# A change to a kernel

A Trainium2 kernel in raw Bass. Each change is traced through the code before it is run; then its result is given, and at the end why.

## The inputs

From the reference program:

~~~python
kernel_name = 'mk_decoder_preln_d1_seqx_r8_9f3df1'
~~~

The reference program's inputs, by name, type and shape:

~~~text
x: float32 [16, 64, 512]
ctx_4096: float32 [16, 64, 512]
L0_attn_Wq: float32 [4096, 512]
L0_attn_bq: float32 [4096]
L0_attn_Wk: float32 [1024, 512]
L0_attn_bk: float32 [1024]
L0_attn_Wv: float32 [1024, 512]
L0_attn_bv: float32 [1024]
L0_attn_Wo: float32 [512, 4096]
L0_attn_M: float32 [8, 128, 128]
L0_attn_z: float32 [8, 128]
L0_xattn_Wq: float32 [512, 4096]
L0_xattn_Wk: float32 [512, 512]
L0_xattn_Wv: float32 [512, 512]
L0_xattn_Wo: float32 [4096, 512]
L0_ffn_router_weight: float32 [64, 512]
L0_ffn_router_bias: float32 [64]
L0_ffn_expert_bias: float32 [64, 512]
~~~

## The kernel

This version passes the check below. Parts that the changes do not touch are left out, as marked.

~~~python
import concourse.bass as bass
from concourse import mybir
from contextlib import ExitStack
def decoder_layer(
    nc: bass.Bass,
    x_in: bass.AP,
    ctx_in: bass.AP,
    attn_Wq: bass.AP,
    attn_bq: bass.AP,
    attn_Wo: bass.AP,
    attn_M: bass.AP,
    attn_z: bass.AP,
# ... lines 13 to 20 left out
):
# ... lines 22 to 25 left out
    AX = mybir.AxisListType.X
    P = 128
    B, S, D = x_in.shape
    NT = B * S // P
# ... lines 30 to 32 left out
    H = attn_Wq.shape[0] // P
    MH = attn_M.shape[0]
    GREP = H // MH
    KV = x_Wk.shape[1] // P
    GH = H // KV
    NE = router_w.shape[0]
# ... lines 39 to 41 left out
    assert (NT, KC, H, MH, KV, GH, NE) == (8, 4, 32, 8, 4, 8, 64)
# ... lines 43 to 53 left out
    keys_dram = nc.dram_tensor("keys_dram", (KV, 2, P, NTOK), F, kind="Internal").ap()
    vals_dram = nc.dram_tensor("vals_dram", (2, NTOK, KV * P), F, kind="Internal").ap()
    q_dram = nc.dram_tensor("q_dram", (KV, NT, P, GH // 2, 2 * P), F, kind="Internal").ap()
    ctx = ExitStack()
    with ctx:
# ... lines 59 to 105 left out
        oT = sb("oT", [P, 2, GH, P], R)
        k_ring = sb("k_ring", [P, 4, 2, P])
        v_ring = sb("v_ring", [P, 2, 2, 2, P], R)
        m1 = sb("m1", [P, HALF])
# ... lines 110 to 112 left out
        bank = [ctx.enter_context(nc.psum_tensor(f"bank{i}", [P, 512], F)) for i in range(8)]
# ... lines 114 to 116 left out
        wo = regA[:, :, :].rearrange("p a (h n) -> p a h n", h=GH)
# ... lines 118 to 121 left out
        q_ring = qbuf[:, 2048:4096].rearrange("p (r j b h s) -> p r j b h s", r=2, j=GH // 2, b=2, h=2)
# ... lines 123 to 150 left out
        wo_raw = raw16[:, :].rearrange("p (h n) -> p h n", h=GH)
# ... lines 152 to 177 left out
        top = wq_flat[:, 15 * NE:16 * NE].rearrange("p (r w n) -> p r w n", r=2, w=4)
        last_meanvar, last_vareps, last_rstd = top[:, 1, 1, 4:6], top[:, 1, 1, 6:7], top[:, 1, 1, 7:8]
# ... lines 180 to 193 left out
        tr_used = sem("tr_used")
        mm_done = sem("mm_done")
        mm_act = sem("mm_act")
# ... lines 197 to 226 left out
        t_lo = sem("t_lo")
        wo_hi = sem("wo_hi")
        wo_lo = sem("wo_lo")
# ... lines 230 to 232 left out
        q_done = sem("q_done")
        q_copied = sem("q_copied")
        q_summed = sem("q_summed")
# ... lines 236 to 261 left out
        e_max_ready = sem("e_max_ready")
# ... lines 263 to 281 left out
        tr_order += [(kind, m) for m in range(EARLY, MH) for kind in ("mem", "wo")]
        tr_order += [("latent", t) for t in range(NT)]
# ... lines 284 to 290 left out
        mm_order += [("vlat", t) for t in range(NT)]
        def tr(kind, i):
            return tr_order.index((kind, i))
        def mm(kind, i):
            return mm_order.index((kind, i))
        def mm_act_count(k):
            return sum(kind != "query" for kind, _ in mm_order[:k + 1])
        def mm_dve_count(k):
            return sum(kind in ("query", "memwo") for kind, _ in mm_order[:k + 1])
        def tr_bank(k):
            kind, i = tr_order[k]
            if kind in ("mem", "wo"):
                return bank[(5, 6)[kind == "wo"]] if i < EARLY else bank[kind == "wo"]
            if kind in ("ctx", "latent"):
                return bank[i % 2]
            return bank[(kind, i) == ("x", 0) or (kind == "wqa" and i < NT - 1)]
        def mm_bank(k):
# ... lines 308 to 313 stand in the diff
        FOLD_BUFFER = (2, 0, 1, 2, 0, 1, 0, 1)
        def fold_raw(m):
            r = FOLD_BUFFER[m]
            return woa_third if r == 2 else woa_raw[:, r, :, :, :]
        def x_rows(t):
            if t == 2:
# ... lines 320 to 335 left out
        KPAIRS = KV // 2
        PAIRS = KPAIRS + KV * GH // 2
        LEAD = KPAIRS + 4
        def pair_of(g, t):
            return 4 * g + LEAD + (t + 1) // 2
# ... lines 341 to 344 left out
        def follows(p, n):
            return not isinstance(p, int) or p >= n
        def kv_count(slot, n):
            return 16 * len([j for j in range(n) if j % 3 == slot])
# ... lines 349 to 352 left out
        def _(sp):
# ... lines 354 to 380 left out
            for m in range(1, MH):
                if m < 3:
                    sp.wait_ge(tr_done, tr("ctx", 4 * m - 1) + 1)
# ... lines 384 to 386 left out
            sp.wait_ge(tr_done, tr("mem", EARLY - 1) + 1)
            sp.dma_start(mem[:, :, :], mem_heads[:, MH // 2:MH, :]).then_inc(mem_loaded, 16)
            sp.wait_ge(tr_done, tr("wo", MH - 1) + 1)
            load_wkv(0, 1)
            sp.dma_start(wo_raw, wo_rows[:, 0:GH, :]).then_inc(wo_loaded, 16)
            def load_pair(p):
                sp.wait_ge(form_lo, 4 * p if follows(p, 3) else 4)
                sp.dma_start(wq_raw[:, :, :], wq_rows[:, :, bass.ds((p - KPAIRS) * (2 * P), 2 * P)])\
                  .then_inc(wq_loaded, 16)
            def store_keys(p):
                for f in range(2):
                    sp.wait_ge(q_summed, 7 * p + (4, 7)[f])
                    sp.dma_start(keys_dram[2 * p:2 * p + 2, 1, :, f * HALF:(f + 1) * HALF].rearrange("h d n -> d h n"),
                                 k_stage[:, f, :, :]).then_inc(q_stored[f], 16)
            def store_pair(g, j, p):
                for f in range(2):
                    sp.wait_ge(q_summed, 7 * p + (4, 7)[f])
# ... lines 404 to 422 left out
            for p in range(LEAD):
# ... lines 424 to 437 left out
            sp.wait_ge(q_stored[0], 16 * LEAD)
            def step(g, t, last, first_step=False):
# ... lines 440 to 454 left out
                if t == 1 and not last:
                    sp.wait_ge(wo_lo, 8 * g + 8)
                    sp.dma_start(wo_raw, wo_rows[:, bass.ds(8 * g + 8, GH), :]).then_inc(wo_loaded, 16)
                if first_step:
                    load_pair(LEAD + 2)
                if has_pair(g, t):
                    p = pair_of(g, t)
                    if t % 2 == 0:
                        store_pair(g + (LEAD - KPAIRS + t // 2) // 4, (t // 2) % 4, p)
                    elif has_pair(g, t + 4):
# ... lines 465 to 482 left out
            for t in range(1, NT):
                step(KV - 1, t, True)
                if t >= 4:
                    store(t - 4)
                if t == 1:
                    sp.wait_ge(wo_lo, KV * GH)
# ... lines 489 to 499 left out
        def _(pool):
# ... lines 501 to 513 left out
            for m in range(MH):
# ... lines 515 to 519 left out
                if 2 <= m < MH - 2:
                    pool.wait_ge(tr_done, tr("wo", m - 2) + 1)
# ... lines 522 to 544 left out
            def scale_expert(e):
                if e >= 2:
                    pool.wait_ge(out_written[e % 2], 16 * (e // 2))
                pool.wait_ge(e_sum_ready, e + 1)
                nc.gpsimd.tensor_tensor(e_out_of(e), e_xn_of(e), top[:, e % 2, 2, 2:3].broadcast_to([P, D]),
                                        ALU.mult).then_inc(e_weighted, 1)
                pool.wait_ge(e_weighted, e + 1)
# ... lines 552 to 558 stand in the diff
                    .then_inc(wo_lo, 1)
            for t in range(1, NT):
                if t >= 3:
                    scale_expert(t - 3)
                if t >= 2:
                    root(NT + t)
                if t < NT - 1:
                    v_low(KV - 1, t + 1)
# ... lines 567 to 570 left out
        def _(pe):
            pe.wait_ge(consts_set, 3)
            def tr_free(k):
                last = max([j for j in range(k) if tr_bank(j) is tr_bank(k)], default=None)
                if last is not None:
                    pe.wait_ge(tr_used, last + 1)
            def mm_free(k):
                last = max([j for j in range(k) if mm_bank(j) is mm_bank(k)], default=None)
                if last is not None:
                    pe.wait_ge(mm_act, mm_act_count(last))
# ... lines 581 to 588 left out
            def product(k, left, right):
# ... lines 590 to 594 left out
                last.then_inc(mm_done, 1)
            def context_transposes(i, tiles=None):
                pe.wait_ge(ctx_loaded[i], 16)
                for t in tiles or (2 * i, 2 * i + 1):
                    transpose_rows(tr("ctx", t), ctx_raw[:, t, :])
# ... lines 600 to 602 left out
                        lambda b, c: srcT(b, c, half * HALF, HALF))
            def values(k, wkv, srcT, t):
                product(k, lambda a, c: srcT(a, c, t * P, P),
                        lambda b, c: wkv(b, 0)[:, c, :])
            def spin(count):
                for i in range(count):
# ... lines 609 to 620 stand in the diff
                for i, (a, b) in enumerate(PARTS):
                    if i == early:
                        pe.wait_ge(wkv_lo, c + 1)
                    if i == 2 * early:
                        pe.wait_ge(tr_used, tr("ctx", t) + 1)
                    last = nc.tensor.matmul(mm_bank(mm("vctx", t))[:, :], ctxT[:, a, c, t * P:(t + 1) * P],
                                            wkv1(b, 0)[:, c, :], start=c == 0 and i == 0,
                                            stop=c == KC - 1 and i == 2)
                if c == KC - 1:
                    last.then_inc(mm_done, 1)
            for t in range(2, NT):
                pe.wait_ge(tr_used, tr("ctx", t) + 1)
                values(mm("vctx", t), wkv1, ctx_cols, t)
                if t < 4:
                    context_transposes(t)
            def memory_wq(m):
                if m % 2 == 0:
                    pe.wait_ge(wqa_loaded[m // 2], 16)
                transpose_rows(tr("wqa", m), wqa_raw[:, m, :])
            def x_transposes(t):
                pe.wait_ge(xn_ready, t + 1)
                transpose_rows(tr("x", t), x_rows(t))
            def memory_transposes(m):
                k = tr("mem", m)
# ... lines 645 to 648 left out
            def wo_transposes(m):
                k = tr("wo", m)
# ... lines 651 to 656 left out
            def memory_weights(m):
                k = mm("memwo", m)
                mm_free(k)
                pe.wait_ge(tr_used, tr("wo", m) + 1)
# ... lines 661 to 663 left out
                last.then_inc(mm_done, 1)
            x_transposes(0)
            pe.wait_ge(wkv_lo, 2 * KC)
            for i in range(NT):
# ... lines 668 to 678 left out
                keys(mm("kctx", i), wkv1, ctx_cols, i // KV, i % KV)
            def memory_query(i):
                tile, quad = divmod(i, 2)
                pe.wait_ge(tr_used, tr("wqa", MH - 1 if i else 3) + 1)
                product(mm("query", i),
# ... lines 684 to 712 left out
            def memory_output(s):
                t, quad = divmod(s, 2)
                pe.wait_ge(sig_lo, s + 1)
                if s < 2:
                    pe.wait_ge(mm_dve, mm_dve_count(mm("memwo", (EARLY, MH)[s] - 1)))
# ... lines 718 to 727 left out
            def latent_transposes(t):
                pe.wait_ge(xn_ready, NT + t + 1)
                transpose_rows(tr("latent", t), xn[:, t % 2, :])
            for i in range(2 * NT + 4):
                memory_step(i)
            pe.wait_ge(wkv_lo, 3 * KC)
            for t in range(4):
                values(mm("vlat", t), wkv2, xn_cols, t)
                if t in (0, 2):
# ... lines 737 to 742 stand in the diff
                    last = nc.tensor.matmul(k_bank[:, :], forms[:, p[1], a, i, c, :], right(b)[:, c, :],
                                            start=j == 0, stop=j == 5)
                last.then_inc(q_done, 1)
            X, Y, Z = bank[2], bank[3], bank[6]
            def product_1(p):
                pe.wait_ge(form_lo, 4 * p[0] + 1)
                if follows(p[0], 1):
                    pe.wait_ge(q_summed, 7 * p[0] - 4)
                pair_product(p, X, A11, lambda b: x_block(0, 0, b))
            def product_6(p):
                pe.wait_ge(form_lo, 4 * p[0] + 4)
                if follows(p[0], 1):
                    pe.wait_ge(q_summed, 7 * p[0] - 1)
                pair_product(p, Y, S2, lambda b: t_block(T2, b))
            def product_2(p):
                if follows(p[0], 1):
                    pe.wait_ge(q_summed, 7 * p[0])
                pair_product(p, Z, A12, lambda b: x_block(1, 0, b))
            def product_7(p):
# ... lines 762 to 770 stand in the diff
                pair_product(p, Z, S4, lambda b: x_block(1, 1, b))
            pe.wait_ge(mm_act, mm_act_count(mm("vlat", 6)))
            for p in range(LEAD + 1):
# ... lines 774 to 780 stand in the diff
                if p == LEAD:
                    break
                product_2(pair)
                if p == 0:
                    pe.wait_ge(t_lo, 2)
                product_7(pair)
# ... lines 787 to 793 left out
            def project(g, t, release, heads=range(GH)):
# ... lines 795 to 798 left out
                for h in heads:
                    if t == 0:
                        pe.wait_ge(wo_lo, 8 * g + h + 1)
                    for i, (a, b) in enumerate(PARTS):
                        last = nc.tensor.matmul(bank[7][:, :], oT[:, a, h, :], wo[:, b, h, :],
                                                start=h == 0 and i == 0, stop=h == GH - 1 and i == 2)
                    if release and h < GH - 1:
                        last.then_inc(wo_used, 1)
                    if h == GH - 1:
# ... lines 808 to 818 left out
            def router_transposes():
                pe.wait_ge(expert_loaded, 64)
                pe.wait_ge(q_summed, 7 * PAIRS)
# ... lines 822 to 825 left out
            def last_transposes():
                e = NT - 1
                pe.wait_ge(e_xnT_ready, e)
                for half in range(2):
                    pe.wait_ge(proj_added, 8 * (KV - 1) + e + 2 + half)
# ... lines 831 to 835 left out
            def expert_transposes(e):
                if e == NT - 2:
                    pe.wait_ge(proj_added, 8 * (KV - 1) + e + 2)
# ... lines 839 to 883 left out
                    return
                for a in range(2):
                    last = nc.tensor.matmul(bank[2][:, :], e_wT[:, e % 2, :], e_both[:, a, :],
                                            start=a == 0, stop=a == 1)
                last.then_inc(mix_done, 1)
            def step(g, t, last_group, first_step=False):
# ... lines 890 to 895 stand in the diff
                    pe.wait_ge(q_loaded[t % 2], 16 * (4 * g + (t + 1) // 2))
                pe.wait_ge(k_loaded[t % 4], 16 * (2 * g + t // 4 + 1))
                for bb in range(2):
                    if not first_step:
                        pe.wait_ge(pT_lo, 2 * n - 1 + bb)
                    for p in range(4):
# ... lines 902 to 912 left out
                elif pair:
                    product_4(pair)
                divided = not pair and not (last_group and t >= 2)
                front = range(GH - 2) if divided else range(GH)
                if last_group and t == 2:
# ... lines 918 to 923 left out
                if last_group and t >= 2:
                    expert_transposes(t - 2)
                if last_group and t >= 3:
# ... lines 927 to 933 left out
                if last_group and t >= 2:
                    expert_logits(t - 2)
                if last_group and t >= 3:
# ... lines 937 to 940 left out
                elif pair:
                    product_5(pair)
                    product_3(pair)
                elif divided:
                    if t == 0:
                        project(g - 1, 7, True, range(GH - 2, GH))
                    else:
                        project(g, t - 1, False, range(GH - 2, GH))
# ... lines 949 to 967 left out
            for t in range(1, NT):
                step(KV - 1, t, True)
            expert_transposes(NT - 2)
            project_first(KV - 1, NT - 1)
            expert_logits(NT - 2)
            pe.wait_ge(oT_lo, 2 * KV * NT + 2)
            project(KV - 1, NT - 1, False, range(2, 5))
            expert_weights(NT - 3)
            project(KV - 1, NT - 1, False, range(5, GH))
            expert_mix(NT - 3)
            expert_weights(NT - 2)
# ... lines 979 to 984 stand in the diff
        def _(act):
            def high(dst, src):
                return nc.scalar.copy(dst, src)
            def raw_pair(p, head):
                return raw_weights(p)[:, :, head * P:(head + 1) * P]
            def form_dst(slot, a, i):
                return forms[:, slot, a, i:i + 2, :, :].rearrange("p i c n -> p (i c) n")
            def direct_high(p, slot):
                if follows(p, 2):
                    act.wait_ge(wq_loaded, 16 * p)
                    act.wait_ge(q_done, 7 * p - 7)
                high(form_dst(slot, 0, A11), raw_pair(p, 0)).then_inc(form_hi, 1)
            def scale_keys(p):
                if p == 0:
                    act.wait_ge(wq_loaded, 16)
                else:
# ... lines 1001 to 1013 stand in the diff
                    act.wait_ge(q_summed, 7 * p - 5)
                nc.scalar.copy(m1[:, :], bank[2][:, :]).then_inc(q_copied, 1)
            def keep_first(p):
                act.wait_ge(q_summed, 7 * p + 4)
                nc.scalar.copy(q_ring[:, 0, p - KPAIRS, :, :, :], q_stage[:, 0, 0:2, :, :]).then_inc(q_kept, 1)
            def v_high(g, t):
# ... lines 1020 to 1023 left out
            def tr_high(k, dst, src=None):
                act.wait_ge(tr_done, k + 1)
                high(dst, tr_bank(k)[:, :] if src is None else src).then_inc(tr_hi, 1)
# ... lines 1027 to 1035 left out
            def ctx_high(t):
                tr_high(tr("ctx", t), ctxT[:, 0, :, t * P:(t + 1) * P], blocks(tr("ctx", t)))
            def save_kv(k, n, dst, key=False):
                act.wait_ge(mm_done, k + 1)
                if n >= 3:
                    act.wait_ge(kv_written[n % 3], 16 * (n // 3))
                if key:
                    nc.scalar.mul(kv_slots[n % 3], mm_bank(k)[:, :], SCALE).then_inc(mm_act, 1)
                else:
                    nc.scalar.copy(kv_slots[n % 3], mm_bank(k)[:, :]).then_inc(mm_act, 1)
                act.wait_ge(mm_act, mm_act_count(k))
                act.dma_start(dst, kv_slots[n % 3]).then_inc(kv_written[n % 3], 16)
            def save_key(k, n, s, i):
                g, half = i % KV, i // KV
                save_kv(k, n, keys_dram[g, s, :, half * HALF:(half + 1) * HALF], True)
            def save_value(t):
                save_kv(mm("vctx", t), t, vals_dram[0, t * P:(t + 1) * P, :])
# ... lines 1053 to 1073 left out
            def memory_wq(m):
                tr_high(tr("wqa", m), wqaT(0, m // 4)[:, m % 4, :, :], blocks(tr("wqa", m)))
            def x_high(t):
                tr_high(tr("x", t), xn_tile(0, t), half_blocks(tr("x", t)))
            def memory_rows(m):
                tr_high(tr("mem", m), memT[:, 0, :], tr_bank(tr("mem", m))[:, 0:P])
                tr_high(tr("wo", m), wofT[:, 0, :], tr_bank(tr("wo", m))[:, :])
            def memory_weights(m):
                k = mm("memwo", m)
                act.wait_ge(mm_done, k + 1)
                high(memwo[:, 0, m, :], mm_bank(k)[:, :]).then_inc(mm_act, 1)
            x_high(0)
            for i in range(NT):
# ... lines 1087 to 1100 left out
                save_key(mm("kctx", i), NT + i, 0, i)
            def latent_high(t):
                tr_high(tr("latent", t), xn_tile(0, t), half_blocks(tr("latent", t)))
            def memory_step(i):
# ... lines 1105 to 1108 left out
                if i < 2 * NT:
                    act.wait_ge(mm_dve, mm_dve_count(mm("query", i)))
# ... lines 1111 to 1138 left out
                if output_in(i) and i < 2 * NT:
                    latent_high(output_in(i) - 1)
                if i == 2 * NT + 2:
                    latent_high(output_in(i - 1) - 1)
            def save_latent_values(t):
                save_kv(mm("vlat", t), 16 + t, vals_dram[1, t * P:(t + 1) * P, :])
# ... lines 1145 to 1151 stand in the diff
                if t == 0:
                    act.wait_ge(wkv_lo, 3 * KC)
                    scale_keys(0)
                    direct_high(0, 0)
                if t == 2:
                    scale_keys(1)
                if t == 3:
                    summed_high(0, 0)
                    direct_high(1, 1)
# ... lines 1161 to 1174 stand in the diff
                    act.wait_ge(y_done, NT)
                    act.wait_ge(wo_loaded, 16)
                if KPAIRS <= p < LEAD:
                    for h in range(2 * (p - KPAIRS), 2 * (p - KPAIRS) + 2):
                        wo_high(0, h)
                if p == LEAD - 1:
                    v_high(0, 0)
                if KPAIRS <= p < LEAD:
                    keep_first(p)
                if p < LEAD:
# ... lines 1185 to 1191 left out
            def save_last_xn():
                e = NT - 1
                act.wait_ge(logits_done, e - 1)
                for half in range(2):
                    act.wait_ge(e_tr_done, e + half + 1)
                    nc.scalar.copy(e_xnT[:, e % 2, 2 * half:2 * half + 2, :],
                                   bank[6 - half][:, 0:2 * P].rearrange("p (k n) -> p k n", k=2))\
                        .then_inc(e_xnT_ready, 1)
            def scale_rows(e):
# ... lines 1201 to 1205 left out
                nc.scalar.activation(e_out_of(e), resid[:, e, :], ACT.Identity, bias=top[:, e % 2, 2, 4:5],
                                     scale=top[:, e % 2, 2, 3:4]).then_inc(e_scaled, 1)
# ... lines 1208 to 1216 left out
            def expert_exp(e):
                act.wait_ge(e_max_ready, e + 1)
                nc.scalar.activation(small[:, e % 2, 1, :], small[:, e % 2, 0, :], ACT.Exp,
                                     bias=top[:, e % 2, 1, 0:1], accum_out=top[:, e % 2, 2, 0:1])\
                    .then_inc(e_exp_done, 1)
            def step(g, t, last_group, first_step=False):
                n = 8 * g + t
                pair = pair_of(g, t) if has_pair(g, t) else None
                slot = (LEAD + (t + 1) // 2 + 1) % 2
# ... lines 1226 to 1234 left out
                if t % 2 and pair is not None:
                    copy_1(pair)
                if not (last_group and t == 7):
# ... lines 1238 to 1240 left out
                if first_step or t % 2 and has_pair(g, t + 2):
                    summed_high(pair + 1, slot)
                if t == 0 and not first_step:
                    act.wait_ge(wo_loaded, 16 * g + 16)
                    for h in range(4 if pair is not None else 2):
                        act.wait_ge(wo_used, (GH - 1) * (g - 1) + h + 1)
                        wo_high(g, h)
                if last_group and t == 2:
                    expert_high()
                if last_group and t >= 2:
                    save_expert_xn(t - 2)
                if last_group and t >= 3:
# ... lines 1253 to 1258 left out
                if t == 0 and not first_step and pair is None:
# ... lines 1260 to 1262 left out
                if last_group and t == NT - 1:
                    for part in range(2):
                        heads = slice(part * GH // 2, (part + 1) * GH // 2)
                        for bb in range(2):
# ... lines 1267 to 1269 left out
                            high(oT[:, 0, heads, bb * S:(bb + 1) * S],
                                 bank[4 + bb][:, :].rearrange("p (h s) -> p h s", h=GH)[:, heads, :])\
                                .then_inc(oT_hi, 1)
                else:
                    for bb in range(2):
                        act.wait_ge(pv_done, 2 * n + bb + 1)
                        high(oT[:, 0, :, bb * S:(bb + 1) * S],
                             bank[4 + bb][:, :].rearrange("p (h s) -> p h s", h=GH)).then_inc(oT_hi, 1)
                if t == 0 and not first_step:
                    if pair is not None:
                        act.wait_ge(proj_done, 8 * g)
                    for h in range(4 if pair is not None else 5, GH):
                        wo_high(g, h)
                if t % 2 == 0 and has_pair(g, t + 3):
                    direct_high(pair + 2, (slot + 1) % 2)
                if last_group and 2 <= t < NT - 1:
# ... lines 1286 to 1292 left out
                step(2, t, False)
            step(3, 0, False)
            for t in range(1, NT):
                step(KV - 1, t, True)
            save_expert_xn(NT - 2)
            expert_exp(NT - 3)
# ... lines 1299 to 1306 stand in the diff
        @block.vector
        def _(dve):
            steps = [0]
            def settled(ins):
                steps[0] += 1
                ins.then_inc(dve_step, 1)
                dve.wait_ge(dve_step, steps[0])
# ... lines 1314 to 1319 left out
            def tr_low(k, dst, src, high):
                dve.wait_ge(tr_hi, k + 1)
                low(dst, src, high).then_inc(tr_used, 1)
            def moments(src, meanvar=meanvar, vareps=vareps):
                settled(nc.vector.bn_stats(stats[:, :], src))
                settled(nc.vector.bn_aggr(meanvar[:, :], stats[:, :]))
                nc.vector.tensor_scalar(vareps[:, :], meanvar[:, 1:2], LN_EPS, None, ALU.add)\
                    .then_inc(var_ready, 1)
            def scaled(k, src, dst, done):
                dve.wait_ge(rstd_ready, k + 1)
                nc.vector.tensor_scalar(dst, src, meanvar[:, 0:1], rstd[:, 0:1],
                                        ALU.subtract, ALU.mult).then_inc(done, 1)
# ... lines 1332 to 1338 left out
            for t in range(NT):
# ... lines 1340 to 1342 left out
                tr_low(tr("ctx", t), ctxT[:, 1, :, cols], blocks(tr("ctx", t)), ctxT[:, 0, :, cols])
                if t < 2:
                    wkv_low(0, wkv1, 0, 0, ((1,), (2, 3))[t])
            def x_moments(r):
# ... lines 1347 to 1350 left out
                settled(last)
                for t in range(4 * r, 4 * r + 4):
                    last = nc.vector.bn_aggr(x_meanvar[:, t, :], x_stats[:, t, :])
                settled(last)
                nc.vector.tensor_scalar(x_vareps[:, 4 * r:4 * r + 4], x_meanvar[:, 4 * r:4 * r + 4, 1], LN_EPS, None,
                                        ALU.add).then_inc(var_ready, 1)
            def norm_x(t):
                dve.wait_ge(rstd_ready, t // 4 + 1)
                if t >= 6:
                    dve.wait_ge(tr_done, tr("x", t % 2) + 1)
                nc.vector.tensor_scalar(x_rows(t), resid[:, t, :], x_meanvar[:, t, 0:1], x_rstd[:, t:t + 1],
                                        ALU.subtract, ALU.mult).then_inc(xn_ready, 1)
# ... lines 1363 to 1366 left out
            def memory_wq(m):
                tr_low(tr("wqa", m), wqaT(1, m // 4)[:, m % 4, :, :], blocks(tr("wqa", m)),
                       wqaT(0, m // 4)[:, m % 4, :, :])
            def memory_rows(m):
                tr_low(tr("mem", m), memT[:, 1, :], tr_bank(tr("mem", m))[:, 0:P], memT[:, 0, :])
                tr_low(tr("wo", m), wofT[:, 1, :], tr_bank(tr("wo", m))[:, :], wofT[:, 0, :])
            def memory_weights(m):
                k = mm("memwo", m)
                dve.wait_ge(mm_act, mm_act_count(k))
# ... lines 1376 to 1379 left out
            for i in range(NT):
                if i == 0:
                    x_low(tr("x", 0), 0)
                if i + 1 < NT:
                    x_low(tr("x", i + 1), i + 1)
# ... lines 1385 to 1394 left out
            def memory_step(i):
                quad = i % 2
                if i < 2 * NT:
                    k = mm("query", i)
                    dve.wait_ge(mm_done, k + 1)
# ... lines 1400 to 1404 left out
                if 1 <= i <= 2 * NT:
# ... lines 1406 to 1412 left out
                    for j in range(4):
                        head = slice(j * P, (j + 1) * P)
                        last = nc.vector.scalar_tensor_tensor(out=kvout[:, head], in0=sig[:, s % 3, head],
                                                              scalar=1.0, in1=z_all[:, 4 * (s % 2) + j, :],
                                                              op0=ALU.mult, op1=ALU.mult,
# ... lines 1418 to 1420 left out
                    settled(nc.vector.tensor_scalar(r, r, DEN_EPS, None, ALU.add))
# ... lines 1422 to 1441 left out
            def add_memory(t):
# ... lines 1443 to 1446 left out
                if t >= 2:
                    dve.wait_ge(tr_done, tr("latent", t - 2) + 1)
# ... lines 1449 to 1451 left out
            for i in range(2 * NT + 4):
# ... lines 1453 to 1458 left out
                if output_in(i) and i < 2 * NT:
                    x_low(tr("latent", output_in(i) - 1), output_in(i) - 1)
                if i == 2 * NT + 2:
                    x_low(tr("latent", output_in(i - 1) - 1), output_in(i - 1) - 1)
                if output_in(i) is not None and i != 2 * NT - 1:
# ... lines 1464 to 1472 left out
            def t_low(r):
                dve.wait_ge(t_hi, r + 1)
                k = (T2, 3, T4, T1)[r]
                low(t_block(k, 1), sums[:, (1, 2, 3, 0)[r], :, :], t_block(k, 0)).then_inc(t_lo, 1)
            def form_dst(slot, a, i):
                return forms[:, slot, a, i:i + 2, :, :].rearrange("p i c n -> p (i c) n")
# ... lines 1479 to 1491 stand in the diff
                return q_stage[:, half, :, head, :] if follows(p, KPAIRS) else k_stage[:, half, head, :]
            def in_order(p, rows):
                return rows[:, :].rearrange("p (b s) -> p b s", b=8) if follows(p, KPAIRS) else rows[:, :]
            def sum_u2(p):
                dve.wait_ge(q_done, 7 * p + 2)
                dve.wait_ge(q_copied, p + 1)
                if follows(p, 1):
                    dve.wait_ge(q_summed, 7 * p)
                sum_into(u2[:, :], m1[:, :], bank[3][:, :])
            def sum_11(p):
                dve.wait_ge(q_done, 7 * p + 3)
                if not follows(p, 1):
                    dve.wait_ge(t_lo, 2)
                if follows(p, 1):
                    dve.wait_ge(q_stored[0], 16 * p)
                if follows(p, KPAIRS + 1) and not follows(p, LEAD + 1):
                    dve.wait_ge(q_kept, p - KPAIRS)
# ... lines 1509 to 1515 stand in the diff
                dve.wait_ge(q_summed, 7 * p + 3)
                sum_into(staged(p, 0, 1), in_order(p, u3), in_order(p, bank[6]))
            def sum_22(p):
                dve.wait_ge(q_done, 7 * p + 6)
                if not follows(p, 1):
                    dve.wait_ge(t_lo, 3)
                if follows(p, 1):
# ... lines 1523 to 1526 left out
            def sum_12(p):
                dve.wait_ge(q_done, 7 * p + 7)
                dve.wait_ge(q_summed, 7 * p + 6)
# ... lines 1530 to 1533 left out
            def wo_low(g, h):
                dve.wait_ge(wo_hi, 8 * g + h + 1)
                low(wo[:, 1, h, :], wo_raw[:, h, :], wo[:, 0, h, :]).then_inc(wo_lo, 1)
            x_low(tr("latent", NT - 2), NT - 2)
            dve.wait_ge(tr_used, tr("latent", NT // 2 - 1) + 1)
# ... lines 1539 to 1541 left out
            x_low(tr("latent", NT - 1), NT - 1)
            dve.wait_ge(tr_used, len(tr_order))
            block_sum(1, 1, 1)
            block_sum(2, 0, 1)
            dve.wait_ge(t_summed, 4)
            block_difference(0, 2, 0)
            summed_low(0, 0)
            direct_low(1, 1)
            block_difference(2, 1, 2)
            dve.wait_ge(t_summed, 6)
            block_difference(1, 1, 0)
# ... lines 1553 to 1575 stand in the diff
                        wo_low(0, 2 * (p - KPAIRS))
                    sum_12(p)
                    if p >= KPAIRS:
                        wo_low(0, 2 * (p - KPAIRS) + 1)
                if p == LEAD - 1:
                    v_low(0, 0)
            nc.vector.tensor_copy(stats[:, 0:1], meanvar[:, 0:1]).then_inc(proj_added, 1)
# ... lines 1583 to 1586 left out
            def expert_moments(e):
                dve.wait_ge(proj_added, 8 * (KV - 1) + e + 2)
# ... lines 1589 to 1599 left out
            def expert_max(e):
                r = e % 2
                logits, rest = small[:, r, 0, :], small[:, r, 3, :]
# ... lines 1603 to 1605 left out
                if e < NT - 2:
                    nc.vector.tensor_tensor(logits, bank[3][:, 0:NE], rout_b, ALU.add).then_inc(logits_saved, 1)
                    dve.wait_ge(logits_saved, e + 1)
                else:
                    mean, root = moments_of(e)
                    nc.vector.scalar_tensor_tensor(out=small[:, r, 4, :], in0=rout_sums, scalar=mean[:, 0:1],
                                                   in1=bank[3][:, 0:NE], op0=ALU.mult, op1=ALU.add)\
                        .then_inc(logits_saved, 1)
                    dve.wait_ge(logits_saved, e + 1)
# ... lines 1615 to 1623 stand in the diff
                expd, chosen, rest = (small[:, r, i, :] for i in range(1, 4))
                rsum = top[:, r, 2, 1:2]
                dve.wait_ge(e_exp_done, e + 1)
                dve.wait_ge(e_rest_ready, e + 1)
                nc.vector.scalar_tensor_tensor(out=chosen, in0=rest, scalar=TAKEN, in1=expd,
                                               op0=ALU.is_equal, op1=ALU.mult, accum_out=top[:, r, 3, 0:1])
                settled(nc.vector.reciprocal(rsum, top[:, r, 2, 0:1]))
                if e >= 2:
                    dve.wait_ge(e_wT_done, e - 1)
                settled(nc.vector.tensor_scalar(e_split[:, r, 0:NE], chosen, rsum, None, ALU.mult))
                nc.vector.scalar_tensor_tensor(out=e_split[:, r, NE:2 * NE], in0=chosen, scalar=rsum,
                                               in1=e_split[:, r, 0:NE].bitcast(F),
                                               op0=ALU.mult, op1=ALU.subtract).then_inc(e_w_ready, 1)
                nc.vector.tensor_tensor(top[:, r, 2, 2:3], top[:, r, 3, 0:1], rsum, ALU.mult)\
                    .then_inc(e_sum_ready, 1)
            def raw_weights_of(e):
# ... lines 1640 to 1643 left out
                settled(nc.vector.scalar_tensor_tensor(out=chosen, in0=rest, scalar=TAKEN, in1=expd,
                                                       op0=ALU.is_equal, op1=ALU.mult, accum_out=top[:, r, 3, 0:1]))
                dve.wait_ge(e_wT_done, e - 1)
                settled(nc.vector.tensor_copy(e_split[:, r, 0:NE], chosen))
                low(e_split[:, r, NE:2 * NE], chosen, e_split[:, r, 0:NE]).then_inc(e_w_ready, 1)
            def row_factors(e):
                r = e % 2
                mean, root = moments_of(e)
                rsum, esum, factor, offset = (top[:, r, 2, i:i + 1] for i in range(1, 5))
                settled(nc.vector.reciprocal(rsum, top[:, r, 2, 0:1]))
                settled(nc.vector.tensor_scalar(esum, top[:, r, 3, 0:1], rsum, root[:, 0:1], ALU.mult, ALU.mult))
                nc.vector.tensor_scalar(factor, esum, 1.0, None, ALU.add)
                nc.vector.tensor_scalar(offset, esum, mean[:, 0:1], -1.0, ALU.mult, ALU.mult)\
# ... lines 1657 to 1662 left out
            def add_raw_mix(e):
                dve.wait_ge(e_scaled, e + 1)
                dve.wait_ge(mix_done, e + 1)
                nc.vector.scalar_tensor_tensor(out=e_out_of(e), in0=bank[2][:, :], scalar=top[:, e % 2, 2, 1:2],
                                               in1=e_out_of(e), op0=ALU.mult, op1=ALU.add).then_inc(e_out_ready, 1)
            def add_last_mix():
                dve.wait_ge(e_scaled, NT)
                for half in range(2):
                    dve.wait_ge(mix_done, NT + half)
                    rows = e_out_of(NT - 1)[:, half * (D // 2):(half + 1) * (D // 2)]
                    nc.vector.scalar_tensor_tensor(out=rows, in0=bank[half][:, 0:D // 2],
                                                   scalar=top[:, (NT - 1) % 2, 2, 1:2], in1=rows,
                                                   op0=ALU.mult, op1=ALU.add).then_inc(e_out_ready, 1)
            def add_projection(n, t):
                dve.wait_ge(proj_done, n)
                rows = resid[:, (t - 1) % NT, :]
                nc.vector.tensor_tensor(rows, rows, bank[7][:, :], ALU.add).then_inc(proj_added, 1)
            def step(g, t, last_group, first_step=False):
                n = 8 * g + t
                for bb in range(2):
# ... lines 1683 to 1688 stand in the diff
                    expert_moments(t - 2)
                    if t >= 4:
                        add_mix(t - 4)
                    expert_rows(t - 2)
                p = pair_of(g, t) if has_pair(g, t) else None
                slot = (LEAD + (t + 1) // 2 + 1) % 2
                if first_step:
                    sum_11(p)
                if t % 2 and has_pair(g, t + 2):
                    direct_low(p + 1, slot)
                for bb in range(2):
                    dve.wait_ge(exp_done, 2 * n + bb + 1)
                    nc.vector.reciprocal(rrow[:, bb, :], rowsum[:, bb, :]).then_inc(rrow_ready, 1)
                    dve.wait_ge(rrow_ready, 2 * n + bb + 1)
# ... lines 1703 to 1708 stand in the diff
                    if t % 2:
                        sum_u2(p)
                    else:
                        sum_21(p)
                if not last_group:
                    v_low(g, t + 1)
                if first_step or t % 2 and has_pair(g, t + 2):
                    summed_low(p + 1, slot)
                if t == 0 and p is not None and not first_step:
                    for h in range(2):
                        wo_low(g, h)
                if t == 0 and p is None:
                    for h in range(2):
                        wo_low(g, h)
                if p is not None and not first_step:
                    add_projection(n, t)
                for bb in range(2):
                    dve.wait_ge(pT_hi, 2 * n + bb + 1)
                    low(pT[:, bb, 1, :], bank[bb][:, :], pT[:, bb, 0, :]).then_inc(pT_lo, 1)
# ... lines 1728 to 1734 stand in the diff
                if last_group and t >= 2:
                    expert_max(t - 2)
                if p is not None:
                    if t % 2:
                        sum_11(p)
                        sum_u3(p)
# ... lines 1741 to 1744 left out
                for part in range(2 if last_group and t == NT - 1 else 1):
                    for bb in range(2):
                        dve.wait_ge(oT_hi, 2 * n + 2 * part + bb + 1)
                        heads = slice(part * GH // 2, (part + 1) * GH // 2) if last_group and t == NT - 1 else slice(0, GH)
                        cols = slice(bb * S, (bb + 1) * S)
                        low(oT[:, 1, heads, cols], bank[4 + bb][:, :].rearrange("p (h s) -> p h s", h=GH)[:, heads, :],
                            oT[:, 0, heads, cols]).then_inc(oT_lo, 1)
                if t == 0 and not first_step and p is not None:
                    for h in range(4, GH):
                        wo_low(g, h)
                if last_group and t == NT - 1:
                    expert_moments(t - 1)
                if last_group and t >= 2:
# ... lines 1758 to 1766 left out
            for t in range(1, NT):
                step(KV - 1, t, True)
# ... lines 1769 to 1772 left out
            dve.wait_ge(proj_done, KV * NT)
# ... lines 1774 to 1777 left out
            dve.wait_ge(proj_added, 8 * KV + 2)
# ... lines 1779 to 1788 left out
def kernel(**inputs):
# ... lines 1790 to 1795 left out
    for name in _INS:
        a = _np.ascontiguousarray(inputs[name])
        arrays[f"in_{name}"] = a
        args.append(nc.dram_tensor(f"in_{name}", a.shape, _mybir.dt.from_np(a.dtype), kind="ExternalInput").ap())
    shape = inputs["x"].shape
    args.append(nc.dram_tensor("out_x", shape, _mybir.dt.float32, kind="ExternalOutput").ap())
# ... lines 1802 to 1804 left out
~~~

## The check

Each version is built for the chip and then run in the instruction-level simulator with its race detector on. The run must end, and the outputs must be finite and agree with the reference within bounds. A version can fail by a data race, a semaphore race, a deadlock, NaN or inf, wrong values, a read of memory that it has not written, or a refusal by the build. The simulator fills memory that was never written with NaN and refuses most reads of bytes that still belong to an earlier tile.

## Change 1, to the kernel above

~~~diff
--- before.py
+++ after.py
@@ -308,6 +308,8 @@
             kind, i = mm_order[k]
             if kind == "memwo":
                 return bank[4] if i % 2 else bank[7]
+            if (kind, i) == ("vlat", NT - 1):
+                return bank[0]
             return bank[2 + i % 2]
         def sig_bank(i):
             return bank[5 + i % 2]
@@ -552,7 +554,7 @@
                 nc.gpsimd.tensor_tensor(e_out_of(e), e_out_of(e), resid[:, e, :], ALU.add).then_inc(e_scaled, 1)
             pool.wait_ge(form_lo, 4 * PAIRS)
             nc.gpsimd.memset(ones, -1.0).then_inc(ones_set, 1)
-            for h in range(4, GH):
+            for h in range(3, GH - 2):
                 pool.wait_ge(wo_hi, GH * (KV - 1) + h + 1)
                 pool.wait_ge(wo_lo, GH * (KV - 1) + h)
                 nc.gpsimd.tensor_tensor(wo[:, 1, h, :], wo_raw[:, h, :], wo[:, 0, h, :].bitcast(F), ALU.subtract)\
@@ -609,12 +611,12 @@
                     nc.tensor.transpose(bank[7][:, (i % 4) * P:(i % 4 + 1) * P], ident[:, :], ident[:, :])
             spin(11)
             context_transposes(0, (0,))
-            spin(3)
+            spin(1)
             context_transposes(4, (1,))
             for t, c in ((0, 0), (0, 1), (1, 0), (1, 1), (0, 2), (1, 2), (0, 3), (1, 3)):
-                if (t, c) == (0, 3):
+                if (t, c) == (1, 2):
                     context_transposes(1)
-                early = t == 0 and c < 2
+                early = c < 2
                 if early:
                     pe.wait_ge(tr_hi, tr("ctx", t) + 1)
                     pe.wait_ge(wkv_hi, c + 1)
@@ -737,6 +739,8 @@
                     latent_transposes(NT - 2 + t // 2)
             for t in range(4, NT):
                 pe.wait_ge(tr_used, tr("latent", t) + 1)
+                if t == NT - 1:
+                    pe.wait_ge(tr_used, tr("latent", NT - 2) + 1)
                 values(mm("vlat", t), wkv2, xn_cols, t)
             def pair_product(p, k_bank, i, right):
                 for j, (c, (a, b)) in enumerate((c, ab) for c in range(2) for ab in PARTS):
@@ -762,9 +766,11 @@
                 pe.wait_ge(q_copied, p[0] + 1)
                 pair_product(p, X, S3, lambda b: t_block(3, b))
             def product_4(p):
-                pe.wait_ge(q_summed, 7 * p[0] + 2)
+                pe.wait_ge(q_summed, 7 * p[0] + 2 if follows(p[0], 1) else 1)
                 pair_product(p, Z, A22, lambda b: t_block(T4, b))
             def product_5(p):
+                if not follows(p[0], 1):
+                    pe.wait_ge(q_summed, 2)
                 pair_product(p, Y, S1, lambda b: t_block(T1, b))
             def product_3(p):
                 pe.wait_ge(q_summed, 7 * p[0] + 4)
@@ -774,7 +780,6 @@
                 pair = (p, p % 2)
                 product_1(pair)
                 if p == 0:
-                    pe.wait_ge(mm_act, mm_act_count(mm("vlat", 7)))
                     pe.wait_ge(sig_lo, 2 * NT)
                     pe.wait_ge(t_lo, 1)
                 product_6(pair)
@@ -890,6 +895,7 @@
                 n = 8 * g + t
                 pair = (pair_of(g, t), (LEAD + (t + 1) // 2) % 2) if has_pair(g, t) else None
                 if first_step:
+                    pe.wait_ge(mm_act, mm_act_count(mm("vlat", NT - 1)))
                     pe.wait_ge(tr_used, tr("latent", NT - 1) + 1)
                     pe.wait_ge(q_kept, LEAD - KPAIRS)
                 else:
@@ -979,6 +985,7 @@
             last_transposes()
             expert_logits(NT - 1)
             expert_mix(NT - 2)
+            spin(12)
             expert_weights(NT - 1)
             expert_mix(NT - 1)
         @block.scalar
@@ -1001,13 +1008,17 @@
                     act.wait_ge(k_raw_loaded, 16)
                 nc.scalar.mul(raw_weights(p), raw_weights(p), SCALE).then_inc(k_scaled, 1)
                 act.wait_ge(k_scaled, p + 1)
-            def summed_high(p, slot):
+            def outer_high(p, slot):
                 act.wait_ge(form_summed, 4 * p + 1)
                 high(forms[:, slot, 0, S3, :, :], diff[:, :, :]).then_inc(form_hi, 1)
                 act.wait_ge(form_summed, 4 * p + 2)
                 high(form_dst(slot, 0, S1), raw_pair(p, 1)).then_inc(form_hi, 1)
+            def inner_high(p, slot):
                 act.wait_ge(form_summed, 4 * p + 4)
                 high(form_dst(slot, 0, S2), raw_pair(p, 0)).then_inc(form_hi, 1)
+            def summed_high(p, slot):
+                outer_high(p, slot)
+                inner_high(p, slot)
             def copy_1(p):
                 act.wait_ge(q_done, 7 * p + 1)
                 if follows(p, 1):
@@ -1145,7 +1156,7 @@
             def t_high(r):
                 act.wait_ge(t_summed, (7, 6, 8, 5)[r])
                 high(t_block((T2, 3, T4, T1)[r], 0), sums[:, (1, 2, 3, 0)[r], :, :]).then_inc(t_hi, 1)
-            for t in range(NT):
+            for t in range(NT - 1):
                 save_latent_values(t)
                 if t in (0, 2):
                     latent_high(NT - 2 + t // 2)
@@ -1161,14 +1172,16 @@
                 if t == 5:
                     t_high(0)
                 if t == 6:
-                    summed_high(1, 1)
+                    outer_high(1, 1)
+            act.wait_ge(mm_done, mm("vlat", NT - 1) + 1)
             t_high(1)
+            t_high(2)
+            save_latent_values(NT - 1)
             for p in range(LEAD + 1):
-                if p == 0:
-                    t_high(2)
                 copy_1(p)
                 if p == 0:
                     t_high(3)
+                    inner_high(1, 1)
                 if 0 < p < LEAD:
                     summed_high(p + 1, (p + 1) % 2)
                 if p == KPAIRS:
@@ -1299,8 +1312,8 @@
             save_expert_weights(NT - 3)
             expert_exp(NT - 2)
             save_expert_weights(NT - 2)
+            save_last_xn()
             scale_rows(NT - 2)
-            save_last_xn()
             expert_exp(NT - 1)
             save_expert_weights(NT - 1)
             scale_rows(NT - 1)
@@ -1479,13 +1492,17 @@
             def direct_low(p, slot):
                 dve.wait_ge(form_hi, 4 * p + 1)
                 low(form_dst(slot, 1, A11), raw_weights(p)[:, :, 0:P], form_dst(slot, 0, A11)).then_inc(form_lo, 1)
-            def summed_low(p, slot):
+            def outer_low(p, slot):
                 dve.wait_ge(form_hi, 4 * p + 2)
                 low(forms[:, slot, 1, S3, :, :], diff[:, :, :], forms[:, slot, 0, S3, :, :]).then_inc(form_lo, 1)
                 dve.wait_ge(form_hi, 4 * p + 3)
                 low(form_dst(slot, 1, S1), raw_weights(p)[:, :, P:2 * P], form_dst(slot, 0, S1)).then_inc(form_lo, 1)
+            def inner_low(p, slot):
                 dve.wait_ge(form_hi, 4 * p + 4)
                 low(form_dst(slot, 1, S2), raw_weights(p)[:, :, 0:P], form_dst(slot, 0, S2)).then_inc(form_lo, 1)
+            def summed_low(p, slot):
+                outer_low(p, slot)
+                inner_low(p, slot)
             def sum_into(dst, left, k_bank):
                 nc.vector.tensor_tensor(dst, left, k_bank, ALU.add).then_inc(q_summed, 1)
             def staged(p, half, head):
@@ -1509,7 +1526,7 @@
                 sum_into(staged(p, 0, 0), in_order(p, m1), in_order(p, bank[6]))
             def sum_u3(p):
                 dve.wait_ge(q_done, 7 * p + 4)
-                dve.wait_ge(q_summed, 7 * p + 1)
+                dve.wait_ge(q_summed, 7 * p + 2)
                 sum_into(u3[:, :], u2[:, :], bank[2][:, :])
             def sum_21(p):
                 dve.wait_ge(q_done, 7 * p + 5)
@@ -1553,23 +1570,25 @@
             dve.wait_ge(t_summed, 7)
             block_difference(3, 3, 1)
             t_low(0)
-            summed_low(1, 1)
+            outer_low(1, 1)
             t_low(1)
+            t_low(2)
             for p in range(LEAD + 1):
                 if p:
                     direct_low(p + 1, (p + 1) % 2)
+                if p == 0:
+                    sum_11(p)
                 sum_u2(p)
                 if p == 0:
-                    t_low(2)
-                if p < LEAD:
+                    t_low(3)
+                elif p < LEAD:
                     sum_11(p)
-                if p == 0:
-                    t_low(3)
                 if p < LEAD:
                     if p:
-                        summed_low(p + 1, (p + 1) % 2)
+                        outer_low(p + 1, (p + 1) % 2)
                     sum_u3(p)
                     sum_21(p)
+                    inner_low(p + 1, (p + 1) % 2)
                     sum_22(p)
                     sum_u4(p)
                     if p >= KPAIRS:
@@ -1615,9 +1634,14 @@
                     dve.wait_ge(rstd_ready, 2 + NT + e + 1)
                     settled(nc.vector.scalar_tensor_tensor(out=logits, in0=small[:, r, 4, :], scalar=root[:, 0:1],
                                                            in1=rout_b, op0=ALU.mult, op1=ALU.add))
-                settled(nc.vector.max(top[:, r, 0, :], logits))
-                nc.vector.tensor_scalar(top[:, r, 1, 0:1], top[:, r, 0, 0:1], -1.0, None, ALU.mult)\
-                    .then_inc(e_max_ready, 1)
+                if e == NT - 1:
+                    nc.vector.tensor_reduce(top[:, r, 1, 0:1], logits, axis=AX, op=ALU.max, negate=True)\
+                        .then_inc(e_max_ready, 1)
+                    settled(nc.vector.max(top[:, r, 0, :], logits))
+                else:
+                    settled(nc.vector.max(top[:, r, 0, :], logits))
+                    nc.vector.tensor_scalar(top[:, r, 1, 0:1], top[:, r, 0, 0:1], -1.0, None, ALU.mult)\
+                        .then_inc(e_max_ready, 1)
                 nc.vector.match_replace(rest, top[:, r, 0, :], logits, TAKEN).then_inc(e_rest_ready, 1)
             def expert_top(e):
                 r = e % 2
@@ -1683,6 +1707,9 @@
                     dve.wait_ge(scores_done, 2 * n + bb + 1)
                     nc.vector.tensor_reduce(negmax[:, bb, :], bank[bb][:, :].rearrange("p (c n) -> p c n", c=4),
                                             axis=AX, op=ALU.max, negate=True).then_inc(negmax_ready, 1)
+                if last_group and t == 1:
+                    dve.wait_ge(wo_lo, GH * (KV - 1) + GH - 2)
+                    wo_low(KV - 1, GH - 2)
                 if last_group and t == 2:
                     save_router()
                 if last_group and t >= 2:
@@ -1703,6 +1730,8 @@
                     nc.vector.tensor_tensor(probs[:, bb, :, :], probs[:, bb, :, :],
                                             rrow[:, bb, :].unsqueeze(2).broadcast_to([P, 4, P]),
                                             ALU.mult).then_inc(probs_ready, 1)
+                if last_group and t == 1:
+                    wo_low(KV - 1, GH - 1)
                 if first_step:
                     sum_u3(p)
                 if p is not None:
@@ -1728,7 +1757,7 @@
                 if p is None:
                     add_projection(n, t)
                 if t == 0 and not first_step:
-                    for h in range(2, 4):
+                    for h in range(2, 3 if p is None else 4):
                         wo_low(g, h)
                 if last_group and t == 2:
                     expert_low()
~~~

### Trace

1. Hunks in order.
 - mm_bank: vlat 7 moves from bank[3] to bank[0].
 - Pool: the last-group wo_low range goes from h 4..7 to 3..5.
 - PE start: spin 3 to 1, context_transposes(1) moved from before (0,3) to before (1,2), `early` widened to t=1.
 - PE vlat 7: new wait on tr_used for latent 6.
 - product_4 and product_5: the p=0 waits change.
 - PE pair loop: the p=0 wait on vlat 7's mm_act moves to the first step.
 - PE tail: spin(12) added, which writes bank[7].
 - ACT: summed_high split into outer and inner; vlat 7 saved after t_high(1) and t_high(2); inner_high(1,1) after t_high(3); save_last_xn before scale_rows(NT-2).
 - DVE: summed_low split; sum_u3 waits on 7p+2; the p=0 order becomes sum_11, sum_u2; inner_low moves behind sum_21; expert_max for e=7 uses a negated reduce; wo_low heads 6 and 7 go to DVE at t=1; the t=0 range is shortened.

2. Bank 0 for vlat 7. Latent transposes use `bank[i % 2]`, so latent 6 is the last tenant of bank 0. The added `pe.wait_ge(tr_used, tr("latent", NT - 2) + 1)` follows the DVE low read, which itself waits tr_hi, so both readers are done. The next writer of bank 0 is the first step's scores; the moved `mm_act_count(mm("vlat", NT - 1))` wait stands there. Does mm_free misjudge banks? Vlat 7 is the last in mm_order and values goes through product, whose lines are left out; if mm_free is called, bank 0 has no earlier mm tenant and no wait is needed. Vlat 7's former tenancy of bank 3 covered product_6's Y=bank[3]: vlat 5 now is the last user, and `mm_act_count(mm("vlat", 6))` before the loop covers it because ACT counts rise in order. X=bank[2] held vlat 6, covered likewise.

3. Does ACT order deadlock with PE? PE issues vlat 7 before product_1(0). ACT after t=6 waits mm_done of vlat 7, then t_high(1), t_high(2). Vlat 7 needs tr_used latent 7 and 6 only, from DVE x_low before block_difference. That closes. t_high(2) waits t_summed 8, given by DVE block_difference(3,3,1), before t_low(0). The added mm_done wait is met.

4. form_hi and form_lo counts for p=1. ACT for pair 1: direct_high gives 5, outer gives 6 and 7, inner 8; inner_high(1,1) follows t_high(3) in the p=0 trip. Pair 2's direct_high(2,·) must come after; the rest of that trip is left out, but the printed inner_high stands directly behind t_high(3). DVE: direct_low(1,1), outer_low(1,1), then at p=0 inner_low(p+1, slot 1) after sum_21(0): form_lo reaches 8. Then p=1: direct_low(2,0), outer_low(2,0) inside, inner_low(2,0) after sum_21(1). The order is 9, 10, 11, 12, monotone. At p=0 outer is skipped by `if p`, and was emitted beforehand, so each appears once.

5. Can the later inner_low starve PE? product_6(p) waits form_lo 4p+4. For p=1 it needs 8, given after sum_21(0), which waits q_done for product_5(0). PE in trip 0: product_1, 6, 2, 7, then 4, 5, 3 (hidden, but q_done numbering gives X1, Y6, Z2, X7, Z4, Y5, Z3). sum_21(0) needs product_5(0), which precedes trip 1. No cycle. For p = LEAD the inner_low still belongs to trip LEAD-1, giving pair LEAD's form; trip LEAD issues only product_1 and product_6 on PE, then breaks.

6. Trip 0's q_summed order. Sums: DVE now does sum_11 (needs q_done 3), then sum_u2 (needs q_done 2 and q_copied 1). So at p=0 the value 1 means m1+bank6 staged, and 2 means u2. sum_11 reads m1 and bank 6; m1 is written by copy_1, on ACT. sum_11's visible waits are q_done 7p+3, `if not follows(p, 1): dve.wait_ge(t_lo, 2)`, q_stored and q_kept. In the old order q_copied ≥ p+1 was waited by the preceding sum_u2. Now at p=0 sum_11 precedes it. Does any wait order copy_1(0)?

7. copy_1(0) on ACT: copies bank 2 to m1 with q_copied. sum_11's `q_done, 7p+3` is product_2, which does not wait on q_copied; product_7, the next, does. t_lo ≥ 2 is DVE's own t_low(1), waiting t_hi 2 from t_high(1), which ACT issues before copy_1(0). So neither wait closes it. However lines 1509 onward stand between the q_kept wait and `sum_into(staged(p, 0, 0)`; the diff hunk @@ -1509 starts at the sum_into line with new line 1526, so what precedes it is fully printed: the q_kept wait at 1507-1508 old, then 1509. Hunk -1509,7 has three leading context lines, the first being the sum_into line at 1509. Thus nothing is hidden in sum_11.

8. The first step also calls sum_11(p) before sum_u2; is that ordering covered? There p=LEAD; PE trip LEAD does product_1 and product_6 and the rest run in the step. sum_11(LEAD) needs q_done 7p+3; whether copy_1(LEAD) is ordered there depends on sum_u2(LEAD) in trip LEAD of the DVE loop: sum_u2 runs for every p including LEAD, with `dve.wait_ge(q_copied, p + 1)`. So the passing code always had q_copied first. At p=0 the changed code does not.

9. Is there an indirect path? sum_11(0) sees t_lo 2, and DVE earlier issued t_low(2), waiting t_hi 3. ACT's t_hi 3 precedes save_latent_values(6+1) and copy_1. On PE, does product_2(0) wait on anything after copy_1? `if p == 0` waits are sig_lo and t_lo 1; product_2 has a wait only when follows(p,1). The t_lo 2 wait precedes product_7. No path reaches copy_1(0), which needs q_done 1 and sits behind save_latent_values(7), with its kv_written wait and mm_act wait.

10. Timing: copy_1 may in practice finish before product_2 (two products after product_1), but a race detector asks for an order. The Trainium skill says engines synchronise only through semaphores. m1 read by DVE against the write by ACT is unordered; m1 might also still be unwritten on a late ACT.

11. Remaining places. sum_u3 at 7p+2 covers both sums. product_4(0) waits q_summed 1, freeing bank 6; product_5(0) waits 2, freeing bank 3. wo heads at the last group: DVE 0,1,2, Pool 3,4,5, DVE 6 after wo_lo 30, then 7: the chain closes. expert_max's reduce writes top[r,1,0:1], consumed by expert_exp through e_max_ready; max then reads the same logits. spin(12) writes bank[7] after the last projection; last_transposes waits proj_added up to the final halves, so DVE's read of bank 7 is past.

12. Forecast: the unclosed pair is copy_1(0)'s write of m1 against sum_11(0)'s read, present on every build as an unordered access. A data race is expected first.

Verdict before the run: it fails with a data race (chance of passing: 14 in 100).

### Result

The version failed with a data race.

~~~text
RaceCondition: Single-core race (core 0)
READ(m1) without proper synchronization with prior op WRITE(m1) which is Activation instruction #245, but this READ is only synchronized with Activation instructions through #242.
Prior Instruction I-5136 : ACT TensorCopy wait:S[q_done]>=1 out=[dt.float32@m1_set:[[512, 128], [1, 512]]] in=[dt.float32@bank2_set:[[512, 128], [1, 512]]]  update:S[q_copied]++1
Current Instruction I-6811 : DVE TensorTensor wait:S[t_lo]>=2 out=[dt.float32@qbuf_set+2048:[[4096, 128], [1, 512]]] in=[dt.float32@m1_set:[[512, 128], [1, 512]], dt.float32@bank6_set:[[512, 128], [1, 512]]] op=AluOpType.add  update:S[q_summed]++1
~~~

## Trying a fix

Steps 6 to 9 found this fault. I-5136, Activation #245, is `copy_1(0)` writing `m1`; I-6811 is `sum_11(0)` reading it, ordered with Activation only through #242. The hoisted sum lost the `q_copied` wait that `sum_u2` had supplied; `sum_11` must make it for p=0.

~~~diff
--- before.py
+++ after.py
@@ -1520,4 +1520,5 @@
                 if not follows(p, 1):
                     dve.wait_ge(t_lo, 2)
+                    dve.wait_ge(q_copied, 1)
                 if follows(p, 1):
                     dve.wait_ge(q_stored[0], 16 * p)
~~~

`q_copied` reaches 1 when `copy_1(0)` has written `m1`, so the read is ordered. No cycle shows: that copy needs `product_1(0)` and earlier ACT work, none of which waits on `q_summed`. Later pairs keep `sum_u2` first, and no count changes. The main risk is a second fault behind this early one, in the reordered forms, the bank 0 move or the last group's `wo_lo` chain; their printed counts agree. Chance of passing: 77 in 100.

The patched version passed the check.

The pass confirms that `sum_11(0)` lacked order behind the copy; the patched version was not run on a chip. The patch cures the fault. It gives up nothing that was sound, since the sum reads what the copy writes, and it keeps the new order. The printed code shows no other place to mend: later pairs do run `sum_u2` first. The other hunks passed together, and no run tested one alone.

## Why change 1 failed

The rule that decides the case is that engines synchronise only through semaphores, as the Trainium skill's architecture overview states. Before the change `sum_u2(0)` came first on DVE, and its `dve.wait_ge(q_copied, p + 1)` also protected the later read of `m1`. A chip could add stale `m1` if ACT runs late; whether timing hides it is not run.

The trace in hindsight. Steps 6 to 9 decided it, and they hold in what they find of the waits ahead of the moved sum.

Step 5 is false in "sum_21(0) needs product_5(0)" and in "waits q_done for product_5(0)". Its wait is `q_done` 7p+5, thus 5 at p=0, and by the step's own list the fifth product is Z4, `product_4`. The no-cycle finding survives, since `product_4` also precedes trip 1; part of PE's trip is left out, so that order leans on the step code.

The result settles the doubt of step 9: no indirect path reaches `copy_1(0)`. Step 8 opens falsely with "The first step also calls sum_11(p) before sum_u2": `sum_u2(LEAD)` has already run in the loop's last trip, as the same step then finds, so its conclusion holds. Step 7 is false in "lines 1509 onward stand between the q_kept wait" and the sum: line 1509 is the `sum_into` line itself, as the same step then finds, so nothing is hidden there. Step 2's remark on `mm_free` rested on left-out lines of `product`. The patched version passed, so no second fault stood behind this one in the check.

To carry over. When a change moves a consumer ahead of a neighbour on the same engine, list the waits the neighbour performed and check that each operand of the moved consumer is still ordered behind its producer, by a wait of its own, an earlier wait on that engine, a chain through another engine or, for a producer on the same engine, an explicit drain. Here nothing but `q_copied` ordered `m1` on the first trip.
